# Second LayerNorm of the next batch group moved earlier in the slot loop: statistics computed a group ahead with a padded tail, and transposes, logits and router steps rescheduled

A Trainium2 kernel in raw Bass, reviewed for correctness before it was run.

## The reference

~~~python
import numpy as np
import jax
import jax.numpy as jnp
def _softmax(x, axis=-1):
    return jax.nn.softmax(x, axis=axis)
def _gelu(x):
    return jax.nn.gelu(x, approximate=True)
def _silu(x):
    return jax.nn.silu(x)
def _sigmoid(x):
    return jax.nn.sigmoid(x)
def _layernorm(x, axis=-1, eps=1e-05):
    m = jnp.mean(x, axis=axis, keepdims=True)
    v = jnp.var(x, axis=axis, keepdims=True)
    return (x - m) / jnp.sqrt(v + eps)
def _scatter_add(tgt, idx, src, axis=0):
    return tgt.at[idx].add(src)
def _segment_sum(src, seg, n):
    return jax.ops.segment_sum(src, seg, n)
kernel_name = 'mk_xattn_ffn_d1_seqx_r8_ab7498'
def setup_inputs(seed: int=0):
    np.random.seed(seed)
    _w = jnp.asarray
    def _rec_inputs():
        import jax
        import jax.numpy as jnp
        _rk = jax.random.key(seed)
        x = -0.0003929 + 0.9999 * jax.random.normal(jax.random.fold_in(_rk, 1), (16, 128, 128), jnp.float32)
        _lenS = 128 - jax.random.randint(jax.random.fold_in(_rk, 7), (16,), 0, max(1, 128 // 4) + 1, jnp.int32)
        _lenS2 = 77 - jax.random.randint(jax.random.fold_in(_rk, 8), (16,), 0, max(1, 77 // 4) + 1, jnp.int32)
        _ctx_1024P = jax.random.normal(jax.random.fold_in(_rk, 11), (16, 16, 128), jnp.float32)
        _ctx_1024c = jax.random.dirichlet(jax.random.fold_in(_rk, 511), 0.3 * jnp.ones((16,), jnp.float32), (16, 77))
        _ctx_1024t = jnp.einsum('bsk,bkd->bsd', _ctx_1024c, _ctx_1024P)
        _ctx_1024t = _ctx_1024t * jax.lax.rsqrt(jnp.mean(jnp.square(_ctx_1024t)) + 1e-12) * 0.953939
        ctx_1024 = -3.05549e-07 + 0.0199987 * (_ctx_1024t + 0.3 * jax.random.normal(jax.random.fold_in(_rk, 611), (16, 77, 128), jnp.float32))
        return (x, ctx_1024)
    x, ctx_1024 = _rec_inputs()
    def _L0_xattn_setup():
        import jax, jax.numpy as jnp
        import numpy as np
        E, T, H, F = (8, 256, 128, 512)
        key = jax.random.key(seed)
        k1, k2, k3 = jax.random.split(key, 3)
        x = jax.random.normal(k1, (E, T, H), dtype=jnp.float32)
        w1 = jax.random.normal(k2, (E, F, H), dtype=jnp.float32) * 0.02
        w2 = jax.random.normal(k3, (E, F, H), dtype=jnp.float32) * 0.02
        return {'x': x, 'w1': w1, 'w2': w2}
    _L0_xattn_all = _L0_xattn_setup()
    _L0_xattn_in = {k: v for k, v in _L0_xattn_all.items() if k in ()}
    del _L0_xattn_all
    def _L0_ffn_setup():
        import jax, jax.numpy as jnp
        import numpy as np
        H = 128
        M = 64
        E = 16
        TOP_K = 2
        SCALE = 2.5
        NORM_TOPK = True
        B, S = (1, 128)
        def _moe(x, gate_w, w_gate, w_up, w_down, ws_gate, ws_up, ws_down):
            T = x.shape[0]
            shared = jax.nn.silu(x @ ws_gate) * (x @ ws_up) @ ws_down
            scores = jax.nn.sigmoid(x.astype(jnp.float32) @ gate_w.T.astype(jnp.float32))
            topk_w, topk_idx = jax.lax.top_k(scores, TOP_K)
            if NORM_TOPK and TOP_K > 1:
                topk_w = topk_w / (topk_w.sum(-1, keepdims=True) + 1e-20)
            topk_w = topk_w * SCALE
            route = jnp.zeros((T, E), topk_w.dtype).at[jnp.arange(T)[:, None], topk_idx].set(topk_w)
            g = jnp.einsum('th,ehm->etm', x, w_gate)
            u = jnp.einsum('th,ehm->etm', x, w_up)
            eo = jnp.einsum('etm,emh->eth', jax.nn.silu(g) * u, w_down)
            routed = jnp.einsum('te,eth->th', route.astype(x.dtype), eo)
            return routed + shared
        key = jax.random.key(seed)
        ks = jax.random.split(key, 8)
        std = 0.02
        return {'hidden_states': jax.random.normal(ks[0], (B, S, H), jnp.float32), 'gate_w': jax.random.normal(ks[1], (E, H), jnp.float32) * std, 'w_gate': jax.random.normal(ks[2], (E, H, M), jnp.float32) * std, 'w_up': jax.random.normal(ks[3], (E, H, M), jnp.float32) * std, 'w_down': jax.random.normal(ks[4], (E, M, H), jnp.float32) * std, 'ws_gate': jax.random.normal(ks[5], (H, M), jnp.float32) * std, 'ws_up': jax.random.normal(ks[6], (H, M), jnp.float32) * std, 'ws_down': jax.random.normal(ks[7], (M, H), jnp.float32) * std}
    _L0_ffn_all = _L0_ffn_setup()
    _L0_ffn_in = {k: v for k, v in _L0_ffn_all.items() if k in ('gate_w', 'w_gate', 'w_up', 'w_down', 'ws_gate', 'ws_up', 'ws_down')}
    del _L0_ffn_all
    return {'x': x, 'ctx_1024': ctx_1024, 'L0_ffn_gate_w': _L0_ffn_in['gate_w'], 'L0_ffn_w_gate': _L0_ffn_in['w_gate'], 'L0_ffn_w_up': _L0_ffn_in['w_up'], 'L0_ffn_w_down': _L0_ffn_in['w_down'], 'L0_ffn_ws_gate': _L0_ffn_in['ws_gate'], 'L0_ffn_ws_up': _L0_ffn_in['ws_up'], 'L0_ffn_ws_down': _L0_ffn_in['ws_down']}
def reference(x, ctx_1024, L0_ffn_gate_w, L0_ffn_w_gate, L0_ffn_w_up, L0_ffn_w_down, L0_ffn_ws_gate, L0_ffn_ws_up, L0_ffn_ws_down):
    import jax
    import jax.numpy as jnp
    def _L0_xattn_ref(x, w1, w2):
        import jax, jax.numpy as jnp
        import numpy as np
        E, T, H, F = (8, 256, 128, 512)
        h = jnp.einsum('eth,efh->etf', x, w1)
        a = jax.nn.gelu(h, approximate=True)
        return jnp.einsum('etf,efh->eth', a, w2)
    def _L0_ffn_ref(hidden_states, gate_w, w_gate, w_up, w_down, ws_gate, ws_up, ws_down):
        import jax, jax.numpy as jnp
        import numpy as np
        H = 128
        M = 64
        E = 16
        TOP_K = 2
        SCALE = 2.5
        NORM_TOPK = True
        B, S = (1, 128)
        def _moe(x, gate_w, w_gate, w_up, w_down, ws_gate, ws_up, ws_down):
            T = x.shape[0]
            shared = jax.nn.silu(x @ ws_gate) * (x @ ws_up) @ ws_down
            scores = jax.nn.sigmoid(x.astype(jnp.float32) @ gate_w.T.astype(jnp.float32))
            topk_w, topk_idx = jax.lax.top_k(scores, TOP_K)
            if NORM_TOPK and TOP_K > 1:
                topk_w = topk_w / (topk_w.sum(-1, keepdims=True) + 1e-20)
            topk_w = topk_w * SCALE
            route = jnp.zeros((T, E), topk_w.dtype).at[jnp.arange(T)[:, None], topk_idx].set(topk_w)
            g = jnp.einsum('th,ehm->etm', x, w_gate)
            u = jnp.einsum('th,ehm->etm', x, w_up)
            eo = jnp.einsum('etm,emh->eth', jax.nn.silu(g) * u, w_down)
            routed = jnp.einsum('te,eth->th', route.astype(x.dtype), eo)
            return routed + shared
        b, s, h = hidden_states.shape
        x = hidden_states.reshape(-1, h)
        out = _moe(x, gate_w, w_gate, w_up, w_down, ws_gate, ws_up, ws_down)
        return out.reshape(b, s, h)
    x = x + _L0_xattn_ref(_layernorm(x, axis=-1), ctx_1024, ctx_1024)
    x = x + _L0_ffn_ref(_layernorm(x, axis=-1), L0_ffn_gate_w, L0_ffn_w_gate, L0_ffn_w_up, L0_ffn_w_down, L0_ffn_ws_gate, L0_ffn_ws_up, L0_ffn_ws_down)
    return x
_drawn_inputs = setup_inputs
def setup_inputs(seed=0):
    import zlib
    import numpy as np
    out = dict(_drawn_inputs(seed))
    spreads = {}
    factors = {'L0_ffn_gate_w': 8.0,
     'L0_ffn_w_gate': 7.88,
     'L0_ffn_w_up': 7.844,
     'L0_ffn_w_down': 7.826,
     'L0_ffn_ws_gate': 8.0,
     'L0_ffn_ws_up': 8.0,
     'L0_ffn_ws_down': 8.0}
    for name, (base, spread) in spreads.items():
        noise = np.random.default_rng([zlib.crc32(name.encode()), seed]).standard_normal(out[name].shape)
        drawn = base * np.exp(spread * noise) if base else spread * noise
        out[name] = jnp.asarray(drawn.astype(out[name].dtype))
    for name, factor in factors.items():
        out[name] = (out[name] * factor).astype(out[name].dtype)
    return out
~~~

## The kernel before

This version passed the check below.

~~~python
from contextlib import ExitStack
import concourse.bass as bass
from concourse import mybir
def xattn_moe_kernel(nc, x, ctx_kv, ctx_t, gate_t, w_gate, w_up, w_down, ws_gu, ws_down, eye, eye16, spread01, out):
    f32 = mybir.dt.float32
    f32r = mybir.dt.float32r
    bf16 = mybir.dt.bfloat16
    ALU = mybir.AluOpType
    ACT = mybir.ActivationFunctionType
    S, B, H = x.shape
    C = ctx_kv.shape[0]
    E, M = gate_t.shape[1], ws_down.shape[0]
    GB = 4
    NG = B // GB
    T = GB * S
    PAIRS = E // 2
    SLOTS = PAIRS + 1
    WARM = [14, 2, 1, 2, 2, 2]
    LAG = 4
    GBUF = 4
    ABUF = 8
    EPS = 1e-5
    TOPK_EPS = 1e-20
    ROUTE_SCALE = 2.5
    TOP = 2
    TINY = 1e-20
    SATURATED = 20.0
    ABSENT = -3.0
    RPARTS = 3
    BN6, BN2 = 6, 2
    MAX8 = 8
    es = ExitStack()
    with es:
        def sb(name, shape, dt):
            return es.enter_context(nc.sbuf_tensor(name, shape, dt))
        def psum(name):
            return es.enter_context(nc.psum_tensor(name, [128, 512], f32))
        def sem(name):
            return es.enter_context(nc.semaphore(name))
        xs = sb("xs", [S, B, H], f32)
        cs = sb("cs", [C, B, H], f32)
        xn1 = sb("xn1", [S, B, H], f32)
        xn1T = sb("xn1T", [H, 2, GB, S], f32)
        csT = sb("csT", [H, B, C], f32)
        gel = sb("gel", [C, 2, GB, S], f32)
        xn2 = sb("xn2", [S, GB, H], f32)
        xn2T = sb("xn2T", [H, T], f32)
        xH = sb("xH", [H, B * S], f32r)
        xL = sb("xL", [H, B * S], f32r)
        wraw = sb("wraw", [H, 3, E * M], f32)
        wH = sb("wH", [H, 3, E * M], f32r)
        wL = sb("wL", [H, 3, E * M], f32r)
        shraw = sb("shraw", [H, 2 * M], f32)
        shH = sb("shH", [H, 2 * M], f32r)
        shL = sb("shL", [H, 2 * M], f32r)
        shd = sb("shd", [128, H], f32)
        shdH = sb("shdH", [128, H], f32r)
        shdL = sb("shdL", [128, H], f32r)
        gwT = sb("gwT", [H, E], f32)
        silu_s = sb("silu_s", [128, 2, T], f32)
        gated = sb("gated", [128, GBUF, T], f32)
        act = sb("act", [128, ABUF, T], f32)
        actH = sb("actH", [128, ABUF, T], f32r)
        actL = sb("actL", [128, ABUF, T], f32r)
        sh_silu = sb("sh_silu", [128, T], f32)
        sh_act = sb("sh_act", [128, T], f32)
        sh_parts = sb("sh_parts", [128, T], f32r)
        yT = sb("yT", [H, T], f32)
        st1 = sb("st1", [S, B, BN6], f32)
        mv1 = sb("mv1", [S, B, BN2], f32)
        rs1 = sb("rs1", [S, B], f32)
        ve1 = sb("ve1", [S, B], f32)
        nb1 = sb("nb1", [S, B], f32)
        st2 = sb("st2", [S, GB, BN6], f32)
        mv2 = sb("mv2", [S, GB, BN2], f32)
        rs2 = sb("rs2", [S, GB], f32)
        ve2 = sb("ve2", [S, GB], f32)
        nb2 = sb("nb2", [S, GB], f32)
        nm2 = sb("nm2", [S, GB], f32)
        epsc = sb("epsc", [S, GB], f32)
        minus1 = sb("minus1", [S, GB], f32)
        mhalf = sb("mhalf", [S, B], f32)
        SC = E + MAX8 - TOP
        above = sb("above", [S, GB, E], f32)
        near0 = sb("near0", [S, GB, E], f32)
        logit = sb("logit", [S, GB, E], f32)
        logit_c = sb("logit_c", [S, GB, E], f32)
        logit_r = sb("logit_r", [S, GB, E], f32)
        logit_silu = sb("logit_silu", [S, GB, E], f32)
        score = sb("score", [S, GB, SC], f32)
        top8 = sb("top8", [S, GB, MAX8], f32)
        top2 = sb("top2", [S, GB, MAX8], f32)
        picked = sb("picked", [S, GB, SC], f32)
        rsum = sb("rsum", [S, GB], f32)
        rinv = sb("rinv", [S, GB], f32)
        r1 = sb("r1", [S, GB, E], f32)
        r2 = sb("r2", [S, GB, E], f32)
        r3 = sb("r3", [S, GB, E], f32)
        rparts = sb("rparts", [S, GB, 128], bf16)
        routeT = sb("routeT", [RPARTS * E, T], bf16)
        spread = sb("spread", [RPARTS * E, PAIRS, 2, M], bf16)
        warm = sb("warm", [128, T // 2], f32)
        identf = sb("identf", [128, 128], f32)
        identb = sb("identb", [128, 128], bf16)
        pG = [psum("pG0"), psum("pG1")]
        pU = [psum("pU0"), psum("pU1")]
        pR = [psum("pR0"), psum("pR1")]
        pY = psum("pY")
        pA = psum("pA")
        ld_x = [sem(f"ld_x{g}") for g in range(NG)]
        ld_c0 = sem("ld_c0")
        ld_c = sem("ld_c")
        ld_ct0 = sem("ld_ct0")
        ld_ct = sem("ld_ct")
        ld_gw = sem("ld_gw")
        ld_eye = sem("ld_eye")
        ld_eye16 = sem("ld_eye16")
        ld_spread = sem("ld_spread")
        ld_sh = sem("ld_sh")
        ld_shd = sem("ld_shd")
        ld_w = [sem(f"ld_w{i}") for i in range(3)]
        pool_seq = sem("pool_seq")
        dve_seq = sem("dve_seq")
        score_pad = sem("score_pad")
        warm_in = sem("warm_in")
        mv1_ok = sem("mv1_ok")
        rs1_ok = sem("rs1_ok")
        nb1_ok = sem("nb1_ok")
        xn1_ok = sem("xn1_ok")
        xn1a_ok = sem("xn1a_ok")
        xn1_ps = sem("xn1_ps")
        xn1T_ok = sem("xn1T_ok")
        h_ps = sem("h_ps")
        gel_ok = sem("gel_ok")
        att_ps = sem("att_ps")
        x1_ok = sem("x1_ok")
        whi_ok = sem("whi_ok")
        wlo_ok = sem("wlo_ok")
        mv2_ok = sem("mv2_ok")
        rs2_ok = sem("rs2_ok")
        nb2_ok = sem("nb2_ok")
        xn2_ok = sem("xn2_ok")
        xn2_ps = sem("xn2_ps")
        xn2T_ok = sem("xn2T_ok")
        xH_ok = sem("xH_ok")
        xL_ok = sem("xL_ok")
        lg_ps = sem("lg_ps")
        logit_ok = sem("logit_ok")
        lsilu_ok = sem("lsilu_ok")
        score_ok = sem("score_ok")
        rp_ok = sem("rp_ok")
        rt_ps = sem("rt_ps")
        rt_ok = sem("rt_ok")
        gate_ps = sem("gate_ps")
        up_ps = sem("up_ps")
        r_ps = sem("r_ps")
        silu_ok = sem("silu_ok")
        gated_ok = sem("gated_ok")
        act_ok = sem("act_ok")
        shaH_ok = sem("shaH_ok")
        shaL_ok = sem("shaL_ok")
        actH_ok = sem("actH_ok")
        actL_ok = sem("actL_ok")
        y_ps = sem("y_ps")
        yT_ok = sem("yT_ok")
        yt_ps = sem("yt_ps")
        y_ok = sem("y_ok")
        st_out = sem("st_out")
        xn1T_v = [xn1T[:, i] for i in range(2)]
        gel_v = [gel[:, i] for i in range(2)]
        def sh_bank(g):
            return pU[1] if isinstance(g, int) and g == 0 else pU[0]
        def bcast(ap2, n):
            return ap2.unsqueeze(2).to_broadcast([S, GB, n])
        block = es.enter_context(nc.Block())
        @block.sync
        def _(sp):
            def load_x(b0, b1, done):
                sp.dma_start(xs[:, b0:b1, :], x[:, b0:b1, :]).then_inc(done, 16)
            load_x(0, GB, ld_x[0])
            load_x(GB, 2 * GB, ld_x[1])
            sp.dma_start(identf[:, :], eye).then_inc(ld_eye, 16)
            sp.dma_start(csT[:, 0:GB, :], ctx_t[:, 0:GB, :]).then_inc(ld_ct0, 16)
            load_x(2 * GB, 3 * GB, ld_x[2])
            sp.dma_start(cs[:, 0:GB, :], ctx_kv[:, 0:GB, :]).then_inc(ld_c0, 16)
            sp.dma_start(shraw[:, :], ws_gu).then_inc(ld_sh, 16)
            load_x(3 * GB, B, ld_x[3])
            sp.dma_start(wraw[:, 0], w_gate).then_inc(ld_w[0], 16)
            sp.dma_start(csT[:, GB:B, :], ctx_t[:, GB:B, :]).then_inc(ld_ct, 16)
            sp.dma_start(cs[:, GB:B, :], ctx_kv[:, GB:B, :]).then_inc(ld_c, 16)
            sp.dma_start(wraw[:, 1], w_up).then_inc(ld_w[1], 16)
            sp.dma_start(gwT[:, :], gate_t).then_inc(ld_gw, 16)
            sp.dma_start(identb[:, :], eye16).then_inc(ld_eye16, 16)
            sp.dma_start(spread[:, :, :, :], spread01).then_inc(ld_spread, 16)
            sp.dma_start(wraw[:, 2], w_down).then_inc(ld_w[2], 16)
            sp.dma_start(shd[0:M, :], ws_down).then_inc(ld_shd, 16)
            sp.dma_start(shd[M:2 * M, :], ws_down).then_inc(ld_shd, 16)
            def store(g):
                sp.wait_ge(y_ok, g + 1)
                sp.dma_start(out[:, bass.ds(g * GB, GB), :], xs[:, bass.ds(g * GB, GB), :]).then_inc(st_out, 16)
            with sp.Fori(0, NG) as g:
                store(g)
            sp.wait_ge(st_out, 16 * NG)
        @block.gpsimd
        def _(pool):
            seq = [0]
            def chain(ins):
                seq[0] += 1
                ins.then_inc(pool_seq, 1)
                pool.wait_ge(pool_seq, seq[0])
            pool.memset(epsc[:, :], EPS)
            pool.memset(minus1[:, :], -1.0)
            chain(pool.memset(mhalf[:, :], -0.5))
            def rstd(var, ve, rs, n, ready, at, done):
                pool.wait_ge(ready, at)
                chain(pool.tensor_scalar(ve, var, EPS, None, op0=ALU.add))
                pool.tensor_tensor(rs, ve, mhalf[:, 0:n], ALU.pow).then_inc(done, 1)
            for g in range(NG):
                b0, b1 = g * GB, (g + 1) * GB
                rstd(mv1[:, b0:b1, 1], ve1[:, b0:b1], rs1[:, b0:b1], GB, mv1_ok, g + 1, rs1_ok)
                if g == 2:
                    pool.wait_ge(rs1_ok, g + 1)
                    chain(pool.tensor_tensor(nb1[:, b0:b1], mv1[:, b0:b1, 0], rs1[:, b0:b1], ALU.mult))
                    pool.tensor_scalar(nb1[:, b0:b1], nb1[:, b0:b1], -1.0, None, op0=ALU.mult).then_inc(nb1_ok, 1)
            def w_lo(lo, raw, hi, n):
                pool.wait_ge(whi_ok, n)
                pool.tensor_tensor(lo, raw, hi.bitcast(f32), ALU.subtract).then_inc(wlo_ok, 1)
            def x_lo(g):
                pool.wait_ge(xH_ok, g + 1)
                pool.tensor_tensor(xL[:, bass.ds(g * T, T)], xn2T[:, :], xH[:, bass.ds(g * T, T)].bitcast(f32),
                                   ALU.subtract).then_inc(xL_ok, 1)
            def ln2_scales(g, count):
                pool.wait_ge(mv2_ok, g + 1)
                pool.tensor_tensor(nm2[:, :], mv2[:, :, 0], minus1[:, :], ALU.mult)
                pool.tensor_tensor(ve2[:, :], mv2[:, :, 1], epsc[:, :], ALU.add).then_inc(pool_seq, 1)
                pool.wait_ge(pool_seq, count + 1)
                pool.tensor_tensor(rs2[:, :], ve2[:, :], mhalf[:, 0:GB], ALU.pow).then_inc(rs2_ok, 1)
                pool.wait_ge(rs2_ok, g + 1)
                pool.tensor_tensor(nb2[:, :], nm2[:, :], rs2[:, :], ALU.mult).then_inc(nb2_ok, 1)
            def sh_lo(g):
                if isinstance(g, int):
                    pool.wait_ge(wlo_ok, 3)
                else:
                    pool.wait_ge(actL_ok, g * PAIRS)
                pool.wait_ge(shaH_ok, g + 1)
                pool.tensor_tensor(sh_parts[0:M, :], sh_act[M:2 * M, :], sh_parts[M:2 * M, :].bitcast(f32),
                                   ALU.subtract).then_inc(shaL_ok, 1)
                pool.wait_ge(shaL_ok, g + 1)
            def act_lo(g, k):
                i = (k - 1) % ABUF
                pool.wait_ge(actH_ok, g * PAIRS + k)
                pool.tensor_tensor(actL[:, i], act[:, i], actH[:, i].bitcast(f32), ALU.subtract).then_inc(actL_ok, 1)
            w_lo(shL[:, :], shraw[:, :], shH[:, :], 1)
            chain_before = seq[0]
            ln2_scales(0, chain_before)
            w_lo(wL[:, 0], wraw[:, 0], wH[:, 0], 2)
            w_lo(wL[:, 1], wraw[:, 1], wH[:, 1], 3)
            sh_lo(0)
            w_lo(shdL[:, :], shd[:, :], shdH[:, :], 4)
            w_lo(wL[:, 2], wraw[:, 2], wH[:, 2], 5)
            def slots(g, nxt):
                for k in range(3, SLOTS):
                    act_lo(g, k - 2)
                    if nxt and k == 3:
                        ln2_scales(g + 1, chain_before + g + 1)
                    if nxt and k == 7:
                        x_lo(g + 1)
                act_lo(g, SLOTS - 2)
                act_lo(g, SLOTS - 1)
                if nxt:
                    sh_lo(g + 1)
            with pool.Fori(0, NG - 1) as g:
                slots(g, True)
            slots(NG - 1, False)
        @block.scalar
        def _(a):
            a.wait_ge(warm_in, 1)
            a.activation(gel[0:C, 0, 0, 0:1], warm[0:C, 0:1], ACT.Gelu_apprx_tanh)
            def evac(g):
                a.wait_ge(xn1_ps, g + 1)
                a.copy(xn1T_v[g % 2], pG[g % 2][:, :].rearrange("h (b s) -> h b s", s=S)).then_inc(xn1T_ok, 1)
            def gelu(g):
                a.wait_ge(h_ps, g + 1)
                a.activation(gel_v[g % 2], pU[g % 2][0:C, :].rearrange("c (b s) -> c b s", s=S),
                             ACT.Gelu_apprx_tanh).then_inc(gel_ok, 1)
            def w_hi(hi, raw, loaded, transfers=1):
                a.wait_ge(loaded, 16 * transfers)
                a.copy(hi, raw).then_inc(whi_ok, 1)
            def ln2_apply(g, b0, b1):
                a.wait_ge(nb2_ok, g + 1)
                for b in range(b0, b1):
                    a.activation(xn2[:, b, :], xs[:, bass.ds(g * GB + b, 1), :], ACT.Identity, bias=nb2[:, b:b + 1],
                                 scale=rs2[:, b:b + 1]).then_inc(xn2_ok, 1)
            def route_evac(g):
                a.wait_ge(rt_ps, g + 1)
                a.copy(routeT[:, :], pA[0:RPARTS * E, 0:T // 2].bitcast(bf16)).then_inc(rt_ok, 1)
            def ln2_evac(g):
                a.wait_ge(xn2_ps, g + 1)
                a.copy(xn2T[:, :], pA[:, :]).then_inc(xn2T_ok, 1)
            def x_hi(g):
                a.wait_ge(xn2T_ok, g + 1)
                a.copy(xH[:, bass.ds(g * T, T)], xn2T[:, :]).then_inc(xH_ok, 1)
            def logit_silus(g):
                a.wait_ge(logit_ok, g + 1)
                a.activation(logit_silu[:, :, :], logit_c[:, :, :], ACT.Silu).then_inc(lsilu_ok, 1)
            def silu(g, k):
                a.wait_ge(gate_ps, g * SLOTS + k + 1)
                if k == 0:
                    a.activation(sh_silu[M:2 * M, :], sh_bank(g)[0:M, :], ACT.Silu).then_inc(silu_ok, 1)
                else:
                    i = (k - 1) % 2
                    a.activation(silu_s[:, i], pG[i][:, :], ACT.Silu).then_inc(silu_ok, 1)
            def act_hi(g, k):
                i = (k - 1) % ABUF
                a.wait_ge(act_ok, g * PAIRS + k)
                a.copy(actH[:, i], act[:, i]).then_inc(actH_ok, 1)
            def sh_hi(g):
                a.wait_ge(gated_ok, g * SLOTS + 1)
                a.copy(sh_parts[M:2 * M, :], sh_act[M:2 * M, :]).then_inc(shaH_ok, 1)
            def y_copy(g):
                a.wait_ge(y_ps, g + 1)
                a.copy(yT[:, :], pY[:, :]).then_inc(yT_ok, 1)
            evac(0)
            w_hi(shH[:, :], shraw[:, :], ld_sh)
            w_hi(wH[:, 0], wraw[:, 0], ld_w[0])
            gelu(0)
            evac(1)
            a.wait_ge(nb1_ok, 1)
            for b in range(2 * GB, 3 * GB):
                a.activation(xn1[:, b, :], xs[:, b, :], ACT.Identity, bias=nb1[:, b:b + 1],
                             scale=rs1[:, b:b + 1]).then_inc(xn1a_ok, 1)
            gelu(1)
            evac(2)
            w_hi(wH[:, 1], wraw[:, 1], ld_w[1])
            gelu(2)
            ln2_apply(0, 0, GB)
            evac(3)
            ln2_evac(0)
            x_hi(0)
            gelu(3)
            logit_silus(0)
            silu(0, 0)
            silu(0, 1)
            sh_hi(0)
            w_hi(shdH[:, :], shd[:, :], ld_shd, 2)
            w_hi(wH[:, 2], wraw[:, 2], ld_w[2])
            route_evac(0)
            silu(0, 2)
            def slots(g, nxt):
                for k in range(3, SLOTS):
                    if nxt and k == 5:
                        ln2_apply(g + 1, 0, GB // 2)
                    if nxt and k == 6:
                        ln2_evac(g + 1)
                    silu(g, k)
                    if nxt and k == 5:
                        ln2_apply(g + 1, GB // 2, GB)
                    if nxt and k == 7:
                        logit_silus(g + 1)
                    act_hi(g, k - 2)
                    if nxt and k == 6:
                        x_hi(g + 1)
                act_hi(g, SLOTS - 2)
                if nxt:
                    silu(g + 1, 0)
                act_hi(g, SLOTS - 1)
                if nxt:
                    route_evac(g + 1)
                    silu(g + 1, 1)
                    sh_hi(g + 1)
                    silu(g + 1, 2)
                y_copy(g)
            with a.Fori(0, NG - 1) as g:
                slots(g, True)
            slots(NG - 1, False)
        @block.vector
        def _(v):
            seq = [0]
            def chain(ins, base=0):
                seq[0] += 1
                ins.then_inc(dve_seq, 1)
                v.wait_ge(dve_seq, base + seq[0])
            v.memset(warm[:, :], 0.0).then_inc(warm_in, 1)
            v.memset(rparts[:, :, :], 0.0)
            v.memset(score[:, :, E:SC], ABSENT)
            v.memset(top2[:, :, TOP:MAX8], ABSENT).then_inc(score_pad, 1)
            def ln_apply(dst, src, mv, rs):
                return v.tensor_scalar(dst, src, mv, rs, op0=ALU.subtract, op1=ALU.mult)
            def ln1_stats(b0, b1):
                for b in range(b0, b1):
                    if b % GB == 0:
                        v.wait_ge(ld_x[b // GB], 16)
                    last = v.bn_stats(st1[:, b, :], xs[:, b, :])
                chain(last)
                for b in range(b0, b1):
                    last = v.bn_aggr(mv1[:, b, :], st1[:, b, :])
                last.then_inc(mv1_ok, 1)
            def ln1_apply(g):
                v.wait_ge(mv1_ok, g + 1)
                v.wait_ge(rs1_ok, g + 1)
                for b in range(g * GB, (g + 1) * GB):
                    ln_apply(xn1[:, b, :], xs[:, b, :], mv1[:, b, 0:1], rs1[:, b:b + 1]).then_inc(xn1_ok, 1)
            ln1_stats(0, GB)
            ln1_stats(GB, 2 * GB)
            ln1_apply(0)
            ln1_stats(2 * GB, 3 * GB)
            ln1_apply(1)
            ln1_stats(3 * GB, B)
            def residual(g):
                v.wait_ge(att_ps, g + 1)
                sl = xs[:, g * GB:(g + 1) * GB, :]
                v.tensor_tensor(sl, pR[g % 2][:, :].rearrange("s (b h) -> s b h", h=H), sl, ALU.add).then_inc(x1_ok, 1)
            def ln2_stats(g, ch):
                for b in range(GB):
                    last = v.bn_stats(st2[:, b, :], xs[:, bass.ds(g * GB + b, 1), :])
                ch(last)
            def ln2_aggregate():
                for b in range(GB):
                    last = v.bn_aggr(mv2[:, b, :], st2[:, b, :])
                last.then_inc(mv2_ok, 1)
            STEPS_BEFORE = {7: 1, 8: 2}
            STEPS_BETWEEN = {7: 2, 8: 2}
            def router_steps(g, ch):
                lg = pA[:, 0:GB * E].rearrange("s (b e) -> s b e", e=E)
                part = [rparts[:, :, c * E:(c + 1) * E] for c in range(RPARTS)]
                def bounds():
                    v.wait_ge(lg_ps, g + 1)
                    ch(v.tensor_scalar(above[:, :, :], lg, -TINY, TINY, op0=ALU.is_gt, op1=ALU.mult))
                    v.tensor_scalar(logit[:, :, :], lg, SATURATED, None, op0=ALU.min)
                    ch(v.scalar_tensor_tensor(near0[:, :, :], lg, TINY, above[:, :, :],
                                              op0=ALU.is_lt, op1=ALU.mult))
                    v.tensor_tensor(logit_c[:, :, :], near0[:, :, :], logit[:, :, :], ALU.add).then_inc(logit_ok, 1)
                def reciprocals():
                    v.wait_ge(logit_ok, g + 1)
                    ch(v.reciprocal(logit_r[:, :, :], logit_c[:, :, :]))
                def scores():
                    v.wait_ge(lsilu_ok, g + 1)
                    v.tensor_tensor(score[:, :, 0:E], logit_silu[:, :, :], logit_r[:, :, :],
                                    ALU.mult).then_inc(score_ok, 1)
                def largest():
                    v.wait_ge(score_pad, 1)
                    v.wait_ge(score_ok, g + 1)
                    for b in range(GB):
                        last = v.max(top8[:, b, :], score[:, b, 0:E])
                    ch(last)
                def first_two():
                    ch(v.tensor_copy(top2[:, :, 0:TOP], top8[:, :, 0:TOP]))
                    v.scalar_tensor_tensor(rsum[:, :], top8[:, :, 0], TOPK_EPS, top8[:, :, 1],
                                           op0=ALU.add, op1=ALU.add)
                    for b in range(GB):
                        last = v.match_replace(picked[:, b, :], top2[:, b, :], score[:, b, :], ABSENT)
                    ch(last)
                def divide():
                    v.reciprocal(rinv[:, :], rsum[:, :])
                    ch(v.scalar_tensor_tensor(r1[:, :, :], picked[:, :, 0:E], 0.0, score[:, :, 0:E],
                                              op0=ALU.is_lt, op1=ALU.mult))
                def part0():
                    v.scalar_tensor_tensor(part[0], r1[:, :, :], ROUTE_SCALE, bcast(rinv[:, :], E),
                                           op0=ALU.mult, op1=ALU.mult)
                    ch(v.scalar_tensor_tensor(r2[:, :, :], r1[:, :, :], ROUTE_SCALE, bcast(rinv[:, :], E),
                                              op0=ALU.mult, op1=ALU.mult))
                def part1():
                    v.tensor_tensor(part[1], r2[:, :, :], part[0], ALU.subtract)
                    ch(v.tensor_tensor(r3[:, :, :], r2[:, :, :], part[0], ALU.subtract))
                def part2():
                    v.tensor_tensor(part[2], r3[:, :, :], part[1], ALU.subtract).then_inc(rp_ok, 1)
                return [bounds, reciprocals, scores, largest, first_two, divide, part0, part1, part2]
            def gate_up(g, k):
                v.wait_ge(silu_ok, g * SLOTS + k + 1)
                if k == 0:
                    v.tensor_tensor(sh_act[M:2 * M, :], sh_bank(g)[M:2 * M, :], sh_silu[M:2 * M, :],
                                    ALU.mult).then_inc(gated_ok, 1)
                else:
                    i = (k - 1) % 2
                    v.wait_ge(up_ps, g * PAIRS + k)
                    v.tensor_tensor(gated[:, (k - 1) % GBUF], pU[i][:, :], silu_s[:, i], ALU.mult).then_inc(gated_ok, 1)
            def apply_route(g, k):
                i, j = (k - 1) % 2, (k - 1) % ABUF
                v.wait_ge(r_ps, g * PAIRS + k)
                v.wait_ge(gated_ok, g * SLOTS + k + 1)
                v.tensor_tensor(act[:, j], pR[i][:, :], gated[:, (k - 1) % GBUF], ALU.mult).then_inc(act_ok, 1)
            def out_add(g):
                v.wait_ge(yt_ps, g + 1)
                sl = xs[:, bass.ds(g * GB, GB), :]
                v.tensor_tensor(sl, pA[:, :].rearrange("s (b h) -> s b h", h=H), sl, ALU.add).then_inc(y_ok, 1)
            residual(0)
            v.wait_ge(x1_ok, 1)
            ln2_stats(0, chain)
            ln2_aggregate()
            ln1_apply(3)
            residual(1)
            v.wait_ge(xH_ok, 1)
            v.tensor_tensor(xL[:, 0:T], xn2T[:, :], xH[:, 0:T].bitcast(f32), ALU.subtract).then_inc(xL_ok, 1)
            residual(2)
            for step in router_steps(0, chain):
                step()
            gate_up(0, 0)
            residual(3)
            gate_up(0, 1)
            gate_up(0, 2)
            apply_route(0, 1)
            apply_route(0, 2)
            v.wait_ge(x1_ok, NG)
            before = seq[0]
            PER = 10
            def slots(g, nxt):
                seq[0] = before
                def ch(ins):
                    chain(ins, g * PER)
                steps = iter(router_steps(g + 1, ch)) if nxt else iter(())
                def router(n):
                    for _ in range(n):
                        step = next(steps, None)
                        if step:
                            step()
                if nxt:
                    ln2_stats(g + 1, ch)
                for k in range(3, SLOTS):
                    if k >= 7:
                        router(STEPS_BEFORE[k])
                    gate_up(g, k)
                    if nxt and k == 3:
                        ln2_aggregate()
                    if k >= 7:
                        router(STEPS_BETWEEN[k])
                    if k > 3:
                        apply_route(g, k - 1)
                apply_route(g, SLOTS - 1)
                router(99)
                if nxt:
                    assert seq[0] == before + PER, seq[0] - before
                    gate_up(g + 1, 0)
                    gate_up(g + 1, 1)
                    gate_up(g + 1, 2)
                    apply_route(g + 1, 1)
                    apply_route(g + 1, 2)
                out_add(g)
            with v.Fori(0, NG - 1) as g:
                slots(g, True)
            slots(NG - 1, False)
        @block.tensor
        def _(pe):
            def transposes1(g):
                if g >= 2:
                    pe.wait_ge(xn1T_ok, g - 1)
                for b in range(GB):
                    if g == 2:
                        pe.wait_ge(xn1a_ok, b + 1)
                    else:
                        pe.wait_ge(xn1_ok, (g if g < 2 else 2) * GB + b + 1)
                    last = pe.transpose(pG[g % 2][:, b * S:(b + 1) * S], xn1[:, g * GB + b, :], identf[:, :])
                last.then_inc(xn1_ps, 1)
            def attend(g):
                if g <= 1:
                    pe.wait_ge(ld_ct if g else ld_ct0, 16)
                pe.wait_ge(xn1T_ok, g + 1)
                if g >= 2:
                    pe.wait_ge(gel_ok, g - 1)
                for b in range(GB):
                    last = pe.matmul(pU[g % 2][0:C, b * S:(b + 1) * S], csT[:, g * GB + b, :],
                                     xn1T_v[g % 2][:, b, :], start=True, stop=True)
                last.then_inc(h_ps, 1)
            def attend_out(g):
                if g <= 1:
                    pe.wait_ge(ld_c if g else ld_c0, 16)
                pe.wait_ge(gel_ok, g + 1)
                if g >= 2:
                    pe.wait_ge(x1_ok, g - 1)
                for b in range(GB):
                    last = pe.matmul(pR[g % 2][:, b * H:(b + 1) * H], gel_v[g % 2][:, b, :], cs[:, g * GB + b, :],
                                     start=True, stop=True)
                last.then_inc(att_ps, 1)
            def ln2_transposes(g):
                for b in range(GB):
                    pe.wait_ge(xn2_ok, g * GB + b + 1)
                    last = pe.transpose(pA[:, b * S:(b + 1) * S], xn2[:, b, :], identf[:, :])
                last.then_inc(xn2_ps, 1)
            def logits(g):
                pe.wait_ge(xn2T_ok, g + 1)
                for b in range(GB):
                    last = pe.matmul(pA[:, b * E:(b + 1) * E], xn2T[:, b * S:(b + 1) * S], gwT[:, :],
                                     start=True, stop=True)
                last.then_inc(lg_ps, 1)
            def route_transposes(g):
                pe.wait_ge(rp_ok, g + 1)
                pAb = pA[:, 0:T // 2].bitcast(bf16)
                for b in range(GB):
                    last = pe.transpose(pAb[:, b * S:(b + 1) * S], rparts[:, b, :], identb[:, :])
                last.then_inc(rt_ps, 1)
            def three(dst, hi, lo, g):
                th, tl = xH[:, bass.ds(g * T, T)], xL[:, bass.ds(g * T, T)]
                pe.matmul(dst, hi, th, start=True, stop=False)
                pe.matmul(dst, hi, tl, start=False, stop=False)
                return pe.matmul(dst, lo, th, start=False, stop=True)
            def up_gate(g, k, waits=True, between=None, route=True):
                if k == 0:
                    if waits:
                        pe.wait_ge(gated_ok, g * SLOTS - 1)
                    pe.wait_ge(xL_ok, g + 1)
                    three(sh_bank(g)[:, :], shH[:, :], shL[:, :], g).then_inc(gate_ps, 1)
                    return
                q, i = k - 1, (k - 1) % 2
                c0 = q * 2 * M
                if k >= 2 and waits:
                    pe.wait_ge(gated_ok, g * SLOTS + k - 1)
                three(pG[i][:, :], wH[:, 0, c0:c0 + 2 * M], wL[:, 0, c0:c0 + 2 * M], g).then_inc(gate_ps, 1)
                if between:
                    between()
                if k == 1 and waits:
                    pe.wait_ge(gated_ok, g * SLOTS + 1)
                three(pU[i][:, :], wH[:, 1, c0:c0 + 2 * M], wL[:, 1, c0:c0 + 2 * M], g).then_inc(up_ps, 1)
                if route:
                    spread_route(g, k, waits)
            def spread_route(g, k, waits=True):
                if k == 1:
                    pe.wait_ge(rt_ok, g + 1)
                if waits:
                    pe.wait_ge(act_ok, g * PAIRS + k - 2)
                else:
                    pe.wait_ge(x1_ok, NG - 2 + k)
                pe.matmul(pR[(k - 1) % 2][:, :], spread[:, k - 1].rearrange("e a m -> e (a m)"), routeT[:, :],
                          start=True, stop=True).then_inc(r_ps, 1)
            def down(g, k, waits=True, direct=False):
                if k == 0:
                    pe.wait_ge(wlo_ok, 4)
                    pe.wait_ge(shaL_ok, g + 1)
                    pe.matmul(pY[:, :], shdH[:, :], sh_parts[:, :], start=True, stop=False)
                    pe.matmul(pY[:, :], shdL[M:2 * M, :], sh_parts[M:2 * M, :], start=False, stop=False)
                    return
                i, c0 = (k - 1) % ABUF, (k - 1) * H
                if direct:
                    pe.wait_ge(act_ok, g * PAIRS + k)
                    pe.matmul(pY[:, :], wraw[:, 2, c0:c0 + H], act[:, i], start=False, stop=True).then_inc(y_ps, 1)
                    return
                dH, dL = wH[:, 2, c0:c0 + H], wL[:, 2, c0:c0 + H]
                if k == 1:
                    pe.wait_ge(wlo_ok, 5)
                pe.wait_ge(actH_ok, g * PAIRS + k)
                pe.matmul(pY[:, :], dH, actH[:, i], start=False, stop=False)
                pe.matmul(pY[:, :], dL, actH[:, i], start=False, stop=False)
                pe.wait_ge(actL_ok, g * PAIRS + k)
                last = pe.matmul(pY[:, :], dH, actL[:, i], start=False, stop=(k == SLOTS - 1))
                if k == SLOTS - 1:
                    last.then_inc(y_ps, 1)
            def out_transposes(g):
                pe.wait_ge(yT_ok, g + 1)
                for b in range(GB):
                    last = pe.transpose(pA[:, b * H:(b + 1) * H], yT[:, b * S:(b + 1) * S], identf[:, :])
                last.then_inc(yt_ps, 1)
            zero16 = warm[:, :].bitcast(bf16)
            def keep_warm(n):
                for _ in range(n):
                    pe.matmul(pY[:, :], zero16[:, 0:128], zero16, start=True, stop=True)
            pe.wait_ge(warm_in, 1)
            keep_warm(WARM[0])
            pe.wait_ge(ld_eye, 16)
            transposes1(0)
            keep_warm(WARM[1])
            attend(0)
            transposes1(1)
            keep_warm(WARM[2])
            attend_out(0)
            attend(1)
            keep_warm(WARM[3])
            transposes1(2)
            attend_out(1)
            attend(2)
            transposes1(3)
            attend_out(2)
            ln2_transposes(0)
            attend(3)
            pe.wait_ge(ld_gw, 16)
            logits(0)
            keep_warm(WARM[4])
            pe.wait_ge(wlo_ok, 1)
            pe.wait_ge(gel_ok, NG)
            up_gate(0, 0, waits=False)
            attend_out(3)
            pe.wait_ge(wlo_ok, 3)
            up_gate(0, 1, waits=False, route=False)
            pe.wait_ge(ld_eye16, 16)
            route_transposes(0)
            keep_warm(WARM[5])
            pe.wait_ge(ld_spread, 16)
            spread_route(0, 1, waits=False)
            pe.wait_ge(gated_ok, 1)
            up_gate(0, 2, waits=False)
            def slots(g, nxt):
                for k in range(3, SLOTS):
                    up_gate(g, k, between=(lambda: logits(g + 1)) if nxt and k == 6 else None)
                    if k >= LAG:
                        down(g, k - LAG)
                    if nxt and k == 5:
                        ln2_transposes(g + 1)
                if nxt:
                    up_gate(g + 1, 0)
                    down(g, SLOTS - LAG)
                    up_gate(g + 1, 1, between=lambda: down(g, SLOTS - 3), route=False)
                    route_transposes(g + 1)
                    down(g, SLOTS - 2)
                    spread_route(g + 1, 1)
                    up_gate(g + 1, 2, between=lambda: down(g, SLOTS - 1))
                    out_transposes(g)
                else:
                    down(g, SLOTS - LAG)
                    down(g, SLOTS - 3)
                    down(g, SLOTS - 2)
                    down(g, SLOTS - 1, direct=True)
                    out_transposes(g)
            with pe.Fori(0, NG - 1) as g:
                slots(g, True)
            slots(NG - 1, False)
def kernel(x, ctx_1024, L0_ffn_gate_w, L0_ffn_w_gate, L0_ffn_w_up, L0_ffn_w_down, L0_ffn_ws_gate, L0_ffn_ws_up,
           L0_ffn_ws_down):
    import ml_dtypes
    import numpy as np
    import concourse.bacc as bacc
    from concourse import mybir as mb
    from concourse.bass_utils import run_bass_kernel_spmd
    x, ctx = np.asarray(x), np.asarray(ctx_1024)
    w_gate, w_up, w_down = (np.asarray(w) for w in (L0_ffn_w_gate, L0_ffn_w_up, L0_ffn_w_down))
    E, H, M = w_gate.shape
    PARTS = 3
    spread01 = np.tile(np.repeat(np.eye(E), M, axis=1), (PARTS, 1)).reshape(PARTS * E, E // 2, 2, M)
    laid_out = {
        "x": x.transpose(1, 0, 2),
        "ctx_kv": ctx.transpose(1, 0, 2),
        "ctx_t": ctx.transpose(2, 0, 1),
        "gate_t": np.asarray(L0_ffn_gate_w).T,
        "w_gate": w_gate.transpose(1, 0, 2).reshape(H, E * M),
        "w_up": w_up.transpose(1, 0, 2).reshape(H, E * M),
        "w_down": w_down.reshape(E // 2, 2 * M, H).transpose(1, 0, 2).reshape(2 * M, E // 2 * H),
        "ws_gu": np.concatenate([np.asarray(L0_ffn_ws_gate), np.asarray(L0_ffn_ws_up)], axis=1),
        "ws_down": np.asarray(L0_ffn_ws_down),
        "eye": np.eye(128, dtype=np.float32),
        "eye16": np.eye(128).astype(ml_dtypes.bfloat16),
        "spread01": spread01.astype(ml_dtypes.bfloat16),
    }
    nc = bacc.Bacc("TRN2", target_bir_lowering=False, num_devices=1)
    arrays, args = {}, []
    for name, a in laid_out.items():
        a = np.ascontiguousarray(a)
        arrays[f"in_{name}"] = a
        args.append(nc.dram_tensor(f"in_{name}", a.shape, mb.dt.from_np(a.dtype), kind="ExternalInput").ap())
    B, S, _ = x.shape
    args.append(nc.dram_tensor("out_dram", (S, B, H), mb.dt.float32, kind="ExternalOutput").ap())
    xattn_moe_kernel(nc, *args)
    r = run_bass_kernel_spmd(nc, [arrays], core_ids=[0])
    return r.results[0]["out_dram"].transpose(1, 0, 2)
~~~

## The change

The change takes the second LayerNorm and the router of the next group off the critical end of each trip. Statistics for group g+2 are now computed in trip g, so the scales for group g+1 are ready when the trip begins; apply, transpose, logits and most of the router steps then move one or two slots forward. `xs` gains one zeroed group so that the last loop trip can run its look-ahead statistics without a branch. The route transposes move ahead of the next group's first gate matmul so that its spread matmul can follow directly.

~~~diff
--- before.py
+++ after.py
@@ -36,9 +36,9 @@
         def psum(name):
             return es.enter_context(nc.psum_tensor(name, [128, 512], f32))
         def sem(name):
             return es.enter_context(nc.semaphore(name))
-        xs = sb("xs", [S, B, H], f32)
+        xs = sb("xs", [S, B + GB, H], f32)
         cs = sb("cs", [C, B, H], f32)
         xn1 = sb("xn1", [S, B, H], f32)
         xn1T = sb("xn1T", [H, 2, GB, S], f32)
         csT = sb("csT", [H, B, C], f32)
@@ -135,8 +135,9 @@
         att_ps = sem("att_ps")
         x1_ok = sem("x1_ok")
         whi_ok = sem("whi_ok")
         wlo_ok = sem("wlo_ok")
+        pad_ok = sem("pad_ok")
         mv2_ok = sem("mv2_ok")
         rs2_ok = sem("rs2_ok")
         nb2_ok = sem("nb2_ok")
         xn2_ok = sem("xn2_ok")
@@ -209,8 +210,9 @@
                 ins.then_inc(pool_seq, 1)
                 pool.wait_ge(pool_seq, seq[0])
             pool.memset(epsc[:, :], EPS)
             pool.memset(minus1[:, :], -1.0)
+            pool.memset(xs[:, B:B + GB, :], 0.0).then_inc(pad_ok, 1)
             chain(pool.memset(mhalf[:, :], -0.5))
             def rstd(var, ve, rs, n, ready, at, done):
                 pool.wait_ge(ready, at)
                 chain(pool.tensor_scalar(ve, var, EPS, None, op0=ALU.add))
@@ -228,9 +230,11 @@
             def x_lo(g):
                 pool.wait_ge(xH_ok, g + 1)
                 pool.tensor_tensor(xL[:, bass.ds(g * T, T)], xn2T[:, :], xH[:, bass.ds(g * T, T)].bitcast(f32),
                                    ALU.subtract).then_inc(xL_ok, 1)
-            def ln2_scales(g, count):
+            def ln2_scales(g, count, first=False):
+                if not first:
+                    pool.wait_ge(xn2_ok, g * GB)
                 pool.wait_ge(mv2_ok, g + 1)
                 pool.tensor_tensor(nm2[:, :], mv2[:, :, 0], minus1[:, :], ALU.mult)
                 pool.tensor_tensor(ve2[:, :], mv2[:, :, 1], epsc[:, :], ALU.add).then_inc(pool_seq, 1)
                 pool.wait_ge(pool_seq, count + 1)
@@ -251,20 +255,21 @@
                 pool.wait_ge(actH_ok, g * PAIRS + k)
                 pool.tensor_tensor(actL[:, i], act[:, i], actH[:, i].bitcast(f32), ALU.subtract).then_inc(actL_ok, 1)
             w_lo(shL[:, :], shraw[:, :], shH[:, :], 1)
             chain_before = seq[0]
-            ln2_scales(0, chain_before)
+            ln2_scales(0, chain_before, True)
             w_lo(wL[:, 0], wraw[:, 0], wH[:, 0], 2)
             w_lo(wL[:, 1], wraw[:, 1], wH[:, 1], 3)
             sh_lo(0)
             w_lo(shdL[:, :], shd[:, :], shdH[:, :], 4)
             w_lo(wL[:, 2], wraw[:, 2], wH[:, 2], 5)
+            ln2_scales(1, chain_before + 1)
             def slots(g, nxt):
                 for k in range(3, SLOTS):
                     act_lo(g, k - 2)
-                    if nxt and k == 3:
-                        ln2_scales(g + 1, chain_before + g + 1)
-                    if nxt and k == 7:
+                    if nxt and k == 5:
+                        ln2_scales(g + 2, chain_before + g + 2)
+                    if nxt and k == 6:
                         x_lo(g + 1)
                 act_lo(g, SLOTS - 2)
                 act_lo(g, SLOTS - 1)
                 if nxt:
@@ -347,19 +352,19 @@
             route_evac(0)
             silu(0, 2)
             def slots(g, nxt):
                 for k in range(3, SLOTS):
-                    if nxt and k == 5:
+                    if nxt and k == 3:
                         ln2_apply(g + 1, 0, GB // 2)
+                    silu(g, k)
+                    if nxt and k == 3:
+                        ln2_apply(g + 1, GB // 2, GB)
+                    if nxt and k == 4:
+                        ln2_evac(g + 1)
                     if nxt and k == 6:
-                        ln2_evac(g + 1)
-                    silu(g, k)
-                    if nxt and k == 5:
-                        ln2_apply(g + 1, GB // 2, GB)
-                    if nxt and k == 7:
                         logit_silus(g + 1)
                     act_hi(g, k - 2)
-                    if nxt and k == 6:
+                    if nxt and k == 5:
                         x_hi(g + 1)
                 act_hi(g, SLOTS - 2)
                 if nxt:
                     silu(g + 1, 0)
@@ -417,10 +422,10 @@
             def ln2_aggregate():
                 for b in range(GB):
                     last = v.bn_aggr(mv2[:, b, :], st2[:, b, :])
                 last.then_inc(mv2_ok, 1)
-            STEPS_BEFORE = {7: 1, 8: 2}
-            STEPS_BETWEEN = {7: 2, 8: 2}
+            STEPS_BEFORE = [0, 0, 0, 0, 0, 0, 1, 1, 2]
+            STEPS_BETWEEN = [0, 0, 0, 0, 0, 1, 1, 1, 1]
             def router_steps(g, ch):
                 lg = pA[:, 0:GB * E].rearrange("s (b e) -> s b e", e=E)
                 part = [rparts[:, :, c * E:(c + 1) * E] for c in range(RPARTS)]
                 def bounds():
@@ -500,8 +505,11 @@
             gate_up(0, 2)
             apply_route(0, 1)
             apply_route(0, 2)
             v.wait_ge(x1_ok, NG)
+            v.wait_ge(pad_ok, 1)
+            ln2_stats(1, chain)
+            ln2_aggregate()
             before = seq[0]
             PER = 10
             def slots(g, nxt):
                 seq[0] = before
@@ -512,18 +520,16 @@
                     for _ in range(n):
                         step = next(steps, None)
                         if step:
                             step()
-                if nxt:
-                    ln2_stats(g + 1, ch)
                 for k in range(3, SLOTS):
-                    if k >= 7:
-                        router(STEPS_BEFORE[k])
+                    if nxt and k == 4:
+                        ln2_stats(g + 2, ch)
+                    router(STEPS_BEFORE[k])
                     gate_up(g, k)
-                    if nxt and k == 3:
+                    if nxt and k == 4:
                         ln2_aggregate()
-                    if k >= 7:
-                        router(STEPS_BETWEEN[k])
+                    router(STEPS_BETWEEN[k])
                     if k > 3:
                         apply_route(g, k - 1)
                 apply_route(g, SLOTS - 1)
                 router(99)
@@ -569,9 +575,11 @@
                 for b in range(GB):
                     last = pe.matmul(pR[g % 2][:, b * H:(b + 1) * H], gel_v[g % 2][:, b, :], cs[:, g * GB + b, :],
                                      start=True, stop=True)
                 last.then_inc(att_ps, 1)
-            def ln2_transposes(g):
+            def ln2_transposes(g, before=None):
+                if before is not None:
+                    pe.wait_ge(gated_ok, before * SLOTS + 4)
                 for b in range(GB):
                     pe.wait_ge(xn2_ok, g * GB + b + 1)
                     last = pe.transpose(pA[:, b * S:(b + 1) * S], xn2[:, b, :], identf[:, :])
                 last.then_inc(xn2_ps, 1)
@@ -686,20 +694,19 @@
             pe.wait_ge(gated_ok, 1)
             up_gate(0, 2, waits=False)
             def slots(g, nxt):
                 for k in range(3, SLOTS):
-                    up_gate(g, k, between=(lambda: logits(g + 1)) if nxt and k == 6 else None)
+                    up_gate(g, k, between=(lambda: ln2_transposes(g + 1, g)) if nxt and k == 4 else None)
                     if k >= LAG:
                         down(g, k - LAG)
-                    if nxt and k == 5:
-                        ln2_transposes(g + 1)
+                    if nxt and k == 4:
+                        logits(g + 1)
                 if nxt:
                     up_gate(g + 1, 0)
                     down(g, SLOTS - LAG)
-                    up_gate(g + 1, 1, between=lambda: down(g, SLOTS - 3), route=False)
                     route_transposes(g + 1)
+                    up_gate(g + 1, 1, between=lambda: down(g, SLOTS - 3))
                     down(g, SLOTS - 2)
-                    spread_route(g + 1, 1)
                     up_gate(g + 1, 2, between=lambda: down(g, SLOTS - 1))
                     out_transposes(g)
                 else:
                     down(g, SLOTS - LAG)
~~~

## The check

The check is the build for the chip, then a run in the instruction-level simulator with its race detector on. The run must end, and the outputs must be finite and agree with the reference within bounds. The ways it can end:

A. it passes
B. a data race: two accesses to the same memory (SBUF, PSUM or DRAM) that nothing orders, a PSUM bank conflict among them
C. a semaphore race: a wait that different increments can meet, or an increment or clear that is not ordered with a wait and can change what the wait sees
D. deadlock or hang: instructions wait on each other for ever, whether the build finds the cycle, the simulator stops, or the run times out
E. NaN or inf turns up in an output or on the way
F. wrong values: finite, but they differ from the reference by more than the check allows
G. a read of memory that was never written or still holds another tile's data, or an access out of bounds
H. the build refuses the kernel: no space, an operand or instruction that the hardware rules do not allow, or a check of the builder such as low-precision accumulation
I. the chip stops the program with an error

## The review, before the run

Constants: GB=4, NG=4, SLOTS=9, PAIRS=8. The loops run g=0..2, followed by an unrolled g=3 with `nxt=False`.

**Scale buffers, one trip ahead (most at risk).** `rs2`, `nb2` and `mv2` are single buffers.
- Pool's `ln2_scales(g+2)` in trip g overwrites `rs2` and `nb2`, which ScalarE reads in `ln2_apply(g+1)`. The new `pool.wait_ge(xn2_ok, g * GB)` becomes `xn2_ok >= 4(g+2)`. ScalarE reaches that count exactly when group g+1 is fully applied, in slot 3 of trip g. For the pad group the wait is 16, and 16 increments exist.
- That same wait follows `nb2_ok >= g+2`, so reuse of `nm2` and `ve2` is ordered too.
- Vector's `ln2_aggregate` for group g+2 overwrites `mv2`, which Pool reads for group g+1. It comes after `gate_up(g, 3)` and `gate_up(g, 4)`, which wait `silu_ok >= 9g+4` and `9g+5`. ScalarE issues `silu(g, 3)` after `ln2_apply(g+1, 0, 2)`, which waited `nb2_ok >= g+2`. The read is therefore complete.
- Before the loop, `ln2_aggregate()` for group 1 follows `router_steps(0)`. Its `lg_ps` wait descends from `nb2_ok >= 1`.

**Counts.**
- `mv2_ok`: 1, 2, then g+3 per trip, ending at 5. Pool waits 1, 2, 3, 4, 5.
- `pool_seq`: waits are `chain_before` +1, +2, then g+3, with one increment per call.
- `dve_seq`: `before` is taken after the extra pre-loop `chain`. Each trip has 1 statistics step plus 2+1+1+2+1+1+1 router steps, which is 10 = PER, so the assert holds.
- Router steps: slots 5 to 8 take 1, 2, 2 and 3, which is 8; `router(99)` runs `part2`. The lists are indexed only up to 8.

**Pad.** `xs` has 20 groups of H columns, and the largest index is (2+2)*4+3 = 19. Pool's memset raises `pad_ok`, and Vector waits on it before any pad read. Zero variance gives (1e-5)^-0.5, about 316, which is finite and never applied. The extra 2 KiB per partition brings SBUF to roughly 180 KiB, which fits.

**Bank `pA`.** Its users in one trip:
- `out_transposes(g-1)`, read by `out_add(g-1)`.
- `ln2_transposes(g+1)`. The added `gated_ok >= 9g+4` is `gate_up(g, 3)`, which Vector issues after `out_add(g-1)`. Without it, the slot-4 wait of 9g+3 would be too weak.
- `ln2_evac`, then `logits` after `xn2T_ok`.
- `bounds`, then `route_transposes` after `rp_ok`.
- `route_evac`, then `out_transposes(g)` after the `rt_ok` wait in `spread_route(g+1, 1)`.

Every handover has a wait.

**Other reuse.**
- `xn2`: `ln2_evac(g)` waited `xn2_ps` before `ln2_apply(g+1)` writes.
- `xn2T`: `x_lo(g)` finishes before `xL_ok`, which gates `up_gate(g, 0)` and so `silu(g, 0)`, ahead of `ln2_evac(g+1)`. The `logits(g)` read is covered through `logit_ok`.
- `routeT`: `route_evac(g+1)` waits `rt_ps`, which follows `spread_route(g, 8)` in PE order.
- `pR[0]`: the earlier `spread_route(g+1, 1)` waits `act_ok >= 8g+7`, the last reader of that bank.
- `act`, `actH`, `actL` slot 0: `r_ps` for (g+1, 1) now precedes `down(g, 7)`, but `down(g, 1)` is long finished. Slot 1 still follows `down(g, 8)`.
- `pU[0]`: `gated_ok >= 9(g+1)+1` still stands before the up matmul.

**Deadlock.**
- Pre-loop: Pool waits for `mv2_ok` 2. Vector reaches it after `apply_route(0, 2)`, which needs only `wlo_ok` 3 and ScalarE prologue work.
- Slot 4: PE waits on `gate_up(g, 3)`, whose gate and up matmuls were issued in slot 3. `silu(g, 4)` has its gate matmul before the transposes, so `ln2_evac` is reachable.
- Slot 5: `bounds` needs slot-4 `logits`. Slot 6: `logit_silus` needs `bounds`, and `scores` then needs `logit_silus`.
- Tail: `route_transposes` needs `part2`, which needs `r_ps` 8g+8, already issued in slot 8.

No wait points forward into a cycle.

**Numerics.** Operations and operands are unchanged; only their order moves. The pY accumulation stays in its own bank.

The place deserving the least trust is the `mv2` reuse, since its order is only transitive through `silu_ok`; it closes.

Chances: A 92%, B 3%, C 1%, D 2%, E 0.3%, F 0.7%, G 0.5%, H 0.4%, I 0.1%.

Forecast: A

## The result

The version passed the check.

## An earlier try

An earlier version of this change failed with a data race:

~~~text
PsumBankConflict: PSUM bank conflict (core 0): PE WRITE(pA) and the earlier DVE READ(pA) both use PSUM bank 7, partitions 0-31, and nothing orders them: the earlier instruction is DVE instruction #146 and engine PE is only synchronized with DVE instructions through #144. Two engines may not access one 2048-byte PSUM bank within the same 32-partition quadrant at the same time, reads included and whether or not their bytes overlap (here partitions 0-127 on DVE and 0-127 on PE): the bank is one single-ported RAM per partition and the hardware does not arbitrate. On trn2 the NEFF runs to completion and NRT reports TRAINIUM_NC_ERROR_TYPE_PSUM_COLLISION (NRT_EXEC_COMPLETED_WITH_ERR, code 1004), a colliding read can return corrupted data and a colliding Activation or DVE write is mostly dropped; measured for every pairing of a PE write, an Activation read or write and a DVE read or write in one block, clean across quadrants and across banks. Order the two with a semaphore wait, or put them on different banks. (neuron-cc's scheduler fences such pairs, in a pass concourse does not run; Tile serializes the accesses to each PSUM bank.)
[cut]
~~~

From that version to this one:

~~~diff
--- before.py
+++ after.py
@@ -576,7 +576,9 @@
                     last = pe.matmul(pR[g % 2][:, b * H:(b + 1) * H], gel_v[g % 2][:, b, :], cs[:, g * GB + b, :],
                                      start=True, stop=True)
                 last.then_inc(att_ps, 1)
-            def ln2_transposes(g):
+            def ln2_transposes(g, before=None):
+                if before is not None:
+                    pe.wait_ge(gated_ok, before * SLOTS + 4)
                 for b in range(GB):
                     pe.wait_ge(xn2_ok, g * GB + b + 1)
                     last = pe.transpose(pA[:, b * S:(b + 1) * S], xn2[:, b, :], identf[:, :])
@@ -693,7 +695,7 @@
             up_gate(0, 2, waits=False)
             def slots(g, nxt):
                 for k in range(3, SLOTS):
-                    up_gate(g, k, between=(lambda: ln2_transposes(g + 1)) if nxt and k == 4 else None)
+                    up_gate(g, k, between=(lambda: ln2_transposes(g + 1, g)) if nxt and k == 4 else None)
                     if k >= LAG:
                         down(g, k - LAG)
                     if nxt and k == 4:
~~~

## Which parts matter

Each of these was run through the same check:

- the change without its part at lines 504 to 525 (from `before = seq[0]`) of the kernel before: deadlocked ("DeadlockException: Deadlock detected! / simulate(): machine quiescent with 9 timeline(s) still parked — deadlock: /   core 0 I-1350: parked on SemWait { wait: SyncWait { sync_type: semaphore, id: 163, ant_name: Some("y_ok"), wait_mode: sem_ge_reg, wait_value: None, wait_reg: Some("SP_tmp_75") }, receive_overhead_ns: 0 }")

## Why

**Bank `pA`: the guard that the earlier try lacked.** The earlier try failed here with `PE WRITE(pA) and the earlier DVE READ(pA) both use PSUM bank 7`. It differs from this version only by `pe.wait_ge(gated_ok, before * SLOTS + 4)` and the argument that feeds it.

The message's numbers can be counted out. Counting Vector's compute instructions from one, without waits, the prologue ends at #97 with the aggregation for group 1. Trip 0 runs to `apply_route(1, 1)` at #144, `apply_route(1, 2)` at #145 and `out_add(0)` at #146. So the racing write is `ln2_transposes(2)` in trip 1.

Before that point PE had waited `gated_ok >= 9g + 3`, which is `gate_up(g, 2)`. In `spread_route(g, 3)` it had waited `act_ok >= 8g + 1`, which is #144. Both come before `out_add(g - 1)` in Vector's order. The new target, 9g + 4, is `gate_up(g, 3)`, Vector's first `gated_ok` increment after `out_add(g - 1)`.

The value has no slack (by the code, not run). With +3 the wait repeats one PE has already met, so the race stays. With +5, PE would wait for `gate_up(g, 4)` ahead of the transposes. That step needs the up matmul of slot 4, which PE issues after them, so PE would wait on itself.

**Statistics one group ahead.** Without the Vector part from `before = seq[0]`, the kernel deadlocked. That part holds the pre-loop `ln2_stats(1, chain)` and `ln2_aggregate()`, along with the moves of the statistics and router steps inside the loop. In the reverted order:
- Vector's `gate_up(0, 3)` stands before the aggregation that raises `mv2_ok` to 2.
- ScalarE's `ln2_apply(1, ...)` stands before `silu(0, 3)`.
- Pool's `ln2_scales(1, chain_before + 1)` stands before its loop.

So Vector waits on ScalarE for `silu_ok` 4, ScalarE on Pool for `nb2_ok` 2, and Pool on Vector for `mv2_ok` 2. The printed message names only SP's wait on `y_ok`. The cycle is read from the code, and SP's wait fits it, because `out_add(0)` is never reached.

**Single scale buffers.** `pool.wait_ge(xn2_ok, g * GB)` holds `ln2_scales(g + 2)` until group g+1 is applied. The largest target is 16, and `ln2_apply` makes 16 increments in all.

A second chain gives the same order. `mv2_ok >= g + 3` comes after `gate_up(g, 4)`, which needs `silu(g, 4)`, and ScalarE issues that after the apply. By the code the new wait is therefore redundant inside the loop (not run).

**`mv2` reuse.** Aggregation for group g+2 follows `gate_up(g, 3)`. That needs `silu(g, 3)`, which ScalarE issues after waiting `nb2_ok >= g + 2`, so Pool has read the old values. Moving the aggregation ahead of `gate_up(g, 3)` would lose this chain (not run).

**Padded group.** The last look-ahead reads `xs` batches 16 to 19, which are group 4. The shape `[S, B + GB, H]`, Pool's memset and `v.wait_ge(pad_ok, 1)` make that read in bounds, written and ordered. Without the memset and the wait on it the statistics would read never-written memory; without the memset alone, which carries the `pad_ok` increment, Vector would wait for ever (neither run).

**Counts.** Ten chained steps per trip match `PER = 10`, and `before` is taken after the extra pre-loop chain.

**Not settled.** No run leaves out the `xn2_ok` wait, the memset or the earlier `route_transposes`, and none leaves out the `pad_ok` wait alone. No timing is shown, so whether the kernel became faster is open.

## On a chip

No chip run is shown, so values and speed on hardware stay open. The Trainium skill's page "PSUM — Partial Sum Buffer" says the hardware does not arbitrate a bank collision, so on a chip the `pA` handovers rest on these waits alone. Its page "ScalarE: Activation LUTs" describes Gelu and Silu as table approximations; nothing shown says how closely the simulator reproduces them.

## The review in hindsight

The forecast was right. The deciding step was on bank `pA`: "The added `gated_ok >= 9g+4` is `gate_up(g, 3)`, which Vector issues after `out_add(g-1)`. Without it, the slot-4 wait of 9g+3 would be too weak." The earlier try failed at exactly that handover, so the review had named a line on which the result depends.

One detail was incomplete. The strongest cover PE held without the guard was `act_ok >= 8g+1` from `spread_route(g, 3)`, not 9g+3. It still falls two Vector instructions short, so the conclusion stands.

On deadlock the review noted "Vector reaches it after `apply_route(0, 2)`", which is ahead of the loop; the left-out run, with that aggregation back inside the trip, deadlocked. It did not work slot 3 of trip 0 in that paragraph, where `ln2_apply` needs `nb2_ok` 2 before `silu(0, 3)` can run.

The review ranked the scale buffers as most at risk and trusted `mv2` least. By the code, `rs2` and `nb2` are ordered twice over. The failures shown came from the `pA` handover and from the position of the look-ahead statistics.

## What to carry to other kernels

When an operation moves earlier in a software-pipelined loop, find the last accesses to its destination bank by other engines before the new position, those of the previous trip included. Then check that a wait already passed at the new position names an increment carried by each such access or by a later compute instruction or drain of the same engine, or leads back to one through other waits; here the waits that PE had passed stopped two Vector instructions short, and the result was a PSUM bank conflict. When a consumer moves earlier across engines, check whether its producer's first instance has to move ahead of the loop as well. Then trace the first trip on every engine, because the run without the Vector part that holds this prologue deadlocked.
